# A change to a kernel

A Trainium2 kernel in Tile. Each change is traced through the code before it is run; then its result is given, and at the end why.

## The inputs

From the reference program:

~~~python
kernel_name = 'mk_xattn_seq_d4_seqx_r4_3fb1d8'
~~~

The reference program's inputs, by name, type and shape:

~~~text
x: float32 [16, 100, 512]
ctx_2048: float32 [16, 361, 512]
mask_Bx1xSxS2_ff0: float32 [16, 1, 100, 361]
mask_BxS2_bf1: bool [16, 361]
L0_xattn_Wq: float32 [512, 512]
L0_xattn_bq: float32 [512]
L0_xattn_Wk: float32 [512, 128]
L0_xattn_bk: float32 [128]
L0_xattn_Wv: float32 [512, 128]
L0_xattn_bv: float32 [128]
L0_xattn_Wo: float32 [512, 512]
L0_xattn_bo: float32 [512]
L0_xattn_gamma: float32 [512]
L0_xattn_beta: float32 [512]
L1_xattn_ln1_w: float32 [512]
L1_xattn_ln1_b: float32 [512]
L1_xattn_ln2_w: float32 [512]
L1_xattn_ln2_b: float32 [512]
L1_xattn_maa_x: float32 [512]
L1_xattn_maa_w1: float32 [512, 160]
L1_xattn_maa_w2: float32 [5, 32, 512]
L1_xattn_maa_stack: float32 [1, 5, 512]
L1_xattn_time_decay: float32 [512]
L1_xattn_td_w1: float32 [512, 64]
L1_xattn_td_w2: float32 [64, 512]
L1_xattn_u: float32 [32, 16, 1]
L1_xattn_Wr: float32 [512, 512]
L1_xattn_Wk: float32 [512, 512]
L1_xattn_Wv: float32 [512, 512]
L1_xattn_Wg: float32 [512, 512]
L1_xattn_Wo: float32 [512, 512]
L1_xattn_gn_w: float32 [512]
L1_xattn_gn_b: float32 [512]
L1_xattn_ffn_maa_k: float32 [512]
L1_xattn_ffn_maa_r: float32 [512]
L1_xattn_Wfk: float32 [512, 512]
L1_xattn_Wfr: float32 [512, 512]
L1_xattn_Wfv: float32 [512, 512]
L2_xattn_ln1_w: float32 [512]
L2_xattn_ln1_b: float32 [512]
L2_xattn_q_w: float32 [512, 512]
L2_xattn_q_b: float32 [512]
L2_xattn_k_w: float32 [512, 512]
L2_xattn_k_b: float32 [512]
L2_xattn_v_w: float32 [512, 512]
L2_xattn_v_b: float32 [512]
L2_xattn_cproj_w: float32 [512, 512]
L2_xattn_cproj_b: float32 [512]
L2_xattn_ln2_w: float32 [512]
L2_xattn_ln2_b: float32 [512]
L2_xattn_fc_w: float32 [512, 2048]
L2_xattn_fc_b: float32 [2048]
L2_xattn_proj_w: float32 [2048, 512]
L2_xattn_proj_b: float32 [512]
L3_xattn_ln1_w: float32 [512]
L3_xattn_ln1_b: float32 [512]
L3_xattn_ln2_w: float32 [512]
L3_xattn_ln2_b: float32 [512]
L3_xattn_maa_x: float32 [512]
L3_xattn_maa_w1: float32 [512, 160]
L3_xattn_maa_w2: float32 [5, 32, 512]
L3_xattn_maa_stack: float32 [1, 5, 512]
L3_xattn_time_decay: float32 [512]
L3_xattn_td_w1: float32 [512, 64]
L3_xattn_td_w2: float32 [64, 512]
L3_xattn_u: float32 [32, 16, 1]
L3_xattn_Wr: float32 [512, 512]
L3_xattn_Wk: float32 [512, 512]
L3_xattn_Wv: float32 [512, 512]
L3_xattn_Wg: float32 [512, 512]
L3_xattn_Wo: float32 [512, 512]
L3_xattn_gn_w: float32 [512]
L3_xattn_gn_b: float32 [512]
L3_xattn_ffn_maa_k: float32 [512]
L3_xattn_ffn_maa_r: float32 [512]
L3_xattn_Wfk: float32 [512, 512]
L3_xattn_Wfr: float32 [512, 512]
L3_xattn_Wfv: float32 [512, 512]
~~~

## The kernel

This version passes the check below. Parts that the changes do not touch are left out, as marked.

~~~python
from contextlib import ExitStack
from itertools import cycle
import concourse.bass as bass
import concourse.tile as tile
from concourse import mybir
from concourse.masks import make_identity
from concourse._compat import with_exitstack
F32 = mybir.dt.float32
U8 = mybir.dt.uint8
AF = mybir.ActivationFunctionType
ALU = mybir.AluOpType
AX = mybir.AxisListType
B, L, E, S2 = 16, 100, 512, 361
NC = E // 128
G = 4
NG = B // G
T = G * L
# ... lines 18 to 27 left out
def xattn_sequence(ctx: ExitStack, tc: tile.TileContext, d: dict, out: bass.AP):
    nc = tc.nc
    PSUM = bass.MemoryType.PSUM
    const = ctx.enter_context(tc.tile_pool(name="const", bufs=1))
    xpool = ctx.enter_context(tc.tile_pool(name="xres", bufs=1))
    wring = ctx.enter_context(tc.tile_pool(name="wring", bufs=5))
    def psum_bank(es, name, bufs):
        pool = es.enter_context(tc.tile_pool(name=name, bufs=bufs, space=PSUM))
        return lambda n: pool.tile([128, 512], F32, tag="mm", name=n)
# ... lines 37 to 56 left out
    def mm(**kw):
        pin(nc.tensor.matmul(**kw))
    def turn(out, in_, ident):
        pin(nc.tensor.transpose(out, in_, ident))
    def project_pinned(ps, lhs, rhs, n=NC):
        for c in range(n):
            mm(out=ps, lhsT=lhs(c), rhs=rhs(c), start=(c == 0), stop=(c == n - 1))
    class Filler:
        def __init__(self):
            self.pieces, self.later, self.open, self.closed, self.slot = [], [], None, None, 0
        def add(self, us, slot, fn, then=None, delay=1, chain=None):
# ... lines 68 to 107 left out
        def carry(self, slots):
            self.pieces = [(us, s - slots, *rest) for us, s, *rest in self.pieces]
            self.later = [(s - slots, fn) for s, fn in self.later]
            self.closed = None if self.closed is None else self.closed - slots
# ... lines 112 to 115 left out
    class Slots:
        def __init__(self, banks):
            self.now, self.due, self.turns, self.readers = 0, {}, cycle(banks), {}
        def defer(self, k, fn):
            todo = [fn]
            once = lambda: todo and todo.pop()()
            self.due.setdefault(self.now + k, []).append(once)
            return once
        def begin(self):
            for fn in self.due.pop(self.now, []):
                fn()
        def bank(self):
            t = next(self.turns)
            self.readers.pop(id(t), lambda: None)()
            return t
        def read_later(self, bank, fn):
            once = self.readers[id(bank)] = self.defer(1, fn)
            return once
    ident = const.tile([128, 128], F32, name="ident")
    make_identity(nc, ident)
# ... lines 136 to 138 left out
    nc.vector.tensor_reduce(heads8, ident.rearrange("p (h j) -> p h j", j=16), AX.X, ALU.add)
    xb = [xpool.tile([L, E], F32, tag=f"x{b}", name=f"x{b}") for b in range(B)]
    def ln_stats(pool, rows, eps, name, vector=nc.vector, gpsimd=nc.gpsimd):
        n = len(rows)
# ... lines 143 to 145 left out
        for i, row in enumerate(rows):
            st = pool.tile([L, 6], F32, tag="st", name=f"st_{name}_{i}")
            vector.bn_stats(out=st, in_=row)
            vector.bn_aggr(out=mv[:, i, :], in_=st)
        gpsimd.tensor_scalar(ve, mv[:, :, 1], eps, None, ALU.add)
        gpsimd.tensor_tensor(rstd, ve, mhalf[:L, :n], ALU.pow)
        return mv, rstd
    def ln_to_channels(pool, g, w, bb, dst, eps, name, bank):
        rows = [xb[g * G + i] for i in range(G)]
        mv, rstd = ln_stats(pool, rows, eps, name)
        xn = []
        for i in range(G):
            t = pool.tile([L, E], F32, tag="xn", bufs=G + 1, name=f"xn_{name}_{i}")
            nc.vector.tensor_scalar(
                t, rows[i], mv[:, i, 0:1], rstd[:, i : i + 1], ALU.subtract, ALU.mult
            )
            xn.append(t)
        for c in range(NC):
            ps = bank(f"lnT_{name}_{c}")
            for i in range(G):
                nc.tensor.transpose(
                    ps[:, i * L : (i + 1) * L], xn[i][:, c * 128 : (c + 1) * 128], ident[:L, :L]
# ... lines 168 to 172 left out
    def layer0(next_weights):
        with ExitStack() as es:
            one = es.enter_context(tc.tile_pool(name="l0_one", bufs=1))
# ... lines 176 to 184 left out
            rows = one.tile([L, 3, E], F32, name="l0_rows")
# ... lines 186 to 188 left out
            i32 = ident.rearrange("p (r s) -> p s r", s=32)
# ... lines 190 to 193 left out
            nms = [one.tile([L, 4, 128], F32, name=f"nm{i}") for i in range(2)]
# ... lines 195 to 211 left out
            def chain(fill, us, slot, ps, lhs, rhs, then, n=NC, delay=1):
                bank_of = []
                key = object()
                def step(c):
                    if c == 0:
                        bank_of.append(ps())
                    mm(out=bank_of[0][1], lhsT=lhs(c), rhs=rhs(c), start=(c == 0), stop=(c == n - 1))
# ... lines 219 to 253 left out
            def values(fill, b, slot=0):
                vb = []
                key = object()
                def step(j):
                    if j == 0:
                        vb.append(bank(f"v_{b}"))
                    k0 = KEYS[j][0]
                    project_pinned(
                        vb[0][:KW, j * 128 : (j + 1) * 128],
                        lambda c: live[b]["ct"][:, c, k0 : k0 + KW], lambda c: wv[:, c, :],
                    )
                def then():
                    v = vb[0][:KW, : 3 * 128].rearrange("p (j r h s) -> p h j r s", j=3, h=2, s=16)
# ... lines 267 to 271 left out
            def turn_mask(fill, b, slot=0):
                mt = []
                def step():
                    mt.append(bank(f"mT_{b}"))
                    for j, (k0, _) in enumerate(KEYS):
                        turn(mt[0][:KW, j * L : (j + 1) * L], live[b]["mask"][:, k0 : k0 + KW], ident[:L, :L])
# ... lines 278 to 282 left out
            def maxima(b, x):
                par, q = x // 4, x % 4
                mask, kz = live[b]["mask"], live[b]["kz"]
                nm, qz = nms[b % 2], qzs[b // G]
                sl = slice(b % G * L, (b % G + 1) * L)
                ss = [score() for r in range(4)]
                for r in BURST:
                    rs = slice(32 * r, 32 * r + 32)
                    mm(
                        out=ss[r][:L, :S2], lhsT=qz[rs, q, sl], rhs=kz[rs, par, :],
                        start=True, stop=True,
                    )
                for r in range(4):
                    junk = two.tile([L, S2], F32, tag="junk", bufs=1, name=f"junk_{b}_{par}_{q}_{r}")
                    col = 32 * r + par
                    vector.tensor_tensor_reduce(
                        out=junk, in0=ss[r][:L, :S2], in1=mask, scale=-1.0, scalar=FLT_MAX,
                        op0=ALU.add, op1=ALU.min, accum_out=nm[:, q, col : col + 1],
                    )
            def turn_maxima(b):
                ps = bank(f"nmT_{b}")
                for q in BURST:
                    turn(ps[:, q * L : (q + 1) * L], nms[b % 2][:, q, :], ident[:L, :L])
# ... lines 306 to 308 left out
            def weights(fill, b, k):
# ... lines 310 to 312 left out
                sl = slice(b % G * L, (b % G + 1) * L)
                pt = t["pt"][k] = two.tile([KW, 4, T], F32, tag="pt", bufs=7, name=f"pt0_{b}_{k}")
                st = [score() for r in range(4)]
                for r in BURST:
                    rs = slice(32 * r, 32 * r + 32)
                    mm(
                        out=st[r][:KW, :T], lhsT=t["kz"][rs, par, k0 : k0 + KW],
                        rhs=qzs[b // G][rs, :, sl], start=True, stop=False,
                    )
                for r in range(4):
                    rs = slice(32 * r, 32 * r + 32)
                    mm(
                        out=st[r][:KW, :T], lhsT=msel[rs, par, :], rhs=t["nx"][rs, :],
                        start=False, stop=True,
                    )
                for r in range(4):
                    vector.tensor_tensor(
                        pt[:, r, :].rearrange("p (q t) -> p q t", t=L),
                        st[r][:KW, :T].rearrange("p (q t) -> p q t", t=L),
                        t["maskT"][:, j, None, :].to_broadcast([KW, 4, L]), ALU.add,
# ... lines 333 to 343 left out
            def attend(fill, b, k, slot):
                par, j = k // 3, k % 3
                n = KEYS[j][1]
                def step():
                    if k == 0:
                        live[b]["acc"] = ps_acc.tile([128, 512], F32, tag="acc", name=f"acc_{b}")
                    for r in range(4):
                        rs = slice(32 * r, 32 * r + 32)
                        mm(
                            out=live[b]["acc"][rs, :T], lhsT=vzs[b % 2][:n, j, par, rs],
# ... lines 354 to 356 left out
            def sums(fill, b, par, slot):
                def step(q):
                    for r in range(4):
                        rs = slice(32 * r, 32 * r + 32)
                        mm(
                            out=live[b]["acc"][rs, T : T + L], lhsT=osel[:, 4 * par + q, :],
# ... lines 363 to 375 left out
            def divide(fill, b, slot):
                rb = []
                def step():
                    rb.append(bank(f"rb_{b}"))
                    for q in range(4):
                        mm(
# ... lines 382 to 384 left out
                def then():
                    y = live[b]["y"]
                    vector.tensor_tensor(y, rb[0][:, :T], y, ALU.mult)
                fill.add(1.0, slot, step, then, 1, object())
            def output(fill, b, slot):
# ... lines 390 to 398 left out
                def scaled():
                    v, mv, rstd = st["v"], st["mv"], st["rstd"]
                    vector.tensor_scalar(
                        v, v, mv[:, 0, 0:1], rstd[:, 0:1], ALU.subtract, ALU.mult
                    )
                    gpsimd.tensor_tensor(v, v, rows[:, 1, :], ALU.mult)
                    gpsimd.tensor_tensor(xb[b], v, rows[:, 2, :], ALU.add)
# ... lines 406 to 418 left out
            nc.sync.dma_start(out=rows, in_=d["L0_rows"].partition_broadcast(L))
            h8 = heads8.rearrange("p (r two) -> p two r", two=2)
            vector.tensor_reduce(par01, h8, AX.X, ALU.add)
            vector.tensor_scalar(bqs, bq, 0.25, None, ALU.mult)
            vector.tensor_scalar(kb, par01, bk, None, ALU.mult)
            m2 = one.tile([128, 2], F32, name="l0_m2")
            vector.tensor_reduce(m2, i32[:, 0:2, :], AX.X, ALU.add)
            vector.tensor_copy(msel, m2[:, :, None].to_broadcast([128, 2, KW]))
            for t in nms + vzs + [osel]:
                gpsimd.memset(t, 0.0)
            for i in range(8):
                gpsimd.memset(osel[:, i, i : i + 1], 1.0)
                vector.tensor_copy(
                    rsel[:, i % 4, :].rearrange("p (r h c) -> p h r c", h=2, c=16)[:, i // 4],
                    i32[:, i, :, None].to_broadcast([128, 4, 16]),
# ... lines 434 to 451 left out
            project_pinned(ps[:L, :], lambda q: bv.to_broadcast([128, L]), lambda q: wo[:, q, :])
            vector.tensor_tensor(rows[:, 0, :], ps[:L, :], rows[:, 0, :], ALU.add)
            ORDER = ["S0", "S1", "T0", "S2", "T1", "S3", "T2", "S4", "T3", "S5", "T4", "S6", "T5", "S7"]
            for b in range(B):
# ... lines 456 to 461 left out
                gpsimd.tensor_tensor(xb[b], xb[b], rows[:, 0, :], ALU.add)
# ... lines 463 to 480 left out
                if bi < 3 and g + 1 < NG:
                    for q in ((0, 1), (2,), (3,))[bi]:
                        queries(fill, g + 1, q, 4)
                share = fill.total() / len(ORDER)
                due = 0.0
                for slot, (kind, i) in enumerate(ORDER):
                    fill.slot = slot
                    if kind == "T":
                        weights(fill, b, int(i))
                    elif more:
                        maxima(b + 1, int(i))
                    if slot == 0:
                        fill.close()
                        turn_maxima(b)
                    due = fill.run(slot, due + share)
                fill.carry(len(ORDER))
                if b == 1:
                    next_weights()
            attend(fill, B - 1, 5, 0)
            sums(fill, B - 1, 0, 0)
            sums(fill, B - 1, 1, 0)
            divide(fill, B - 1, 1)
            output(fill, B - 1, 2)
            for slot in range(8):
                fill.run(slot, 100.0)
            fill.drain()
    def rwkv_vecs(pool, n):
        t = pool.tile([128, len(RWKV_VECS), NC], F32, tag="vec", name=f"vec_{n}")
        nc.sync.dma_start(out=t, in_=d[f"L{n}_vec"])
        return {k: t[:, i, :] for i, k in enumerate(RWKV_VECS)}
    def rwkv(n, ws, next_weights, last):
        with ExitStack() as es:
            one = es.enter_context(tc.tile_pool(name=f"l{n}a_one", bufs=1))
            two = es.enter_context(tc.tile_pool(name=f"l{n}a_two", bufs=2))
            dram = es.enter_context(
# ... lines 516 to 524 stand in the diff
            w2a = one.tile([128, E], F32, name="maa_w2a")
            nc.sync.dma_start(out=w2a, in_=d[f"L{n}_maa_w2"][0:128, :])
            w2b = one.tile([96, E], F32, name="td_maa_w2")
            nc.sync.dma_start(out=w2b[:64], in_=d[f"L{n}_td_w2"])
            nc.sync.dma_start(out=w2b[64:], in_=d[f"L{n}_maa_w2"][128:160, :])
            td1 = one.tile([128, NC, 64], F32, name="td_w1")
            nc.sync.dma_start(out=td1, in_=d[f"L{n}_td_w1"].rearrange("(c p) n -> p c n", p=128))
            st01 = one.tile([128, NC, B, 2], F32, name="st01")
            nc.sync.dma_start(out=st01, in_=d["st01"])
            s0 = two.tile([128, NC, B, 16], F32, tag="xm", bufs=3, name="s0")
            nc.sync.dma_start(out=s0, in_=d["s0"])
            for k in ("Wk", "Wv", "Wr", "Wg", "Wo"):
                if k not in ws:
                    ws[k] = load_w(d[f"L{n}_{k}"], f"l{n}_{k}")
            gwb = one.tile([128, 2, NC], F32, name="gwb")
            nc.vector.tensor_scalar(gwb[:, 0, :], vec["gn_w"], 0.5, None, ALU.mult)
            nc.vector.tensor_scalar(gwb[:, 1, :], vec["gn_b"], 0.5, None, ALU.mult)
            eps = one.tile([128, 1], F32, name="eps")
            nc.gpsimd.memset(eps, 1e-5)
            ones = one.tile([128, 128], F32, name="ones")
            nc.vector.tensor_copy(
                ones.rearrange("p (h i) -> p h i", i=16),
                heads8[:, :, None].to_broadcast([128, 8, 16]),
            )
            mean = one.tile([128, 128], F32, name="mean")
# ... lines 550 to 563 stand in the diff
            gat = one.tile([128, 4, 32], F32, name="gat")
            nc.gpsimd.memset(gat, 0.0)
            for jg in range(4):
                nc.vector.tensor_copy(
                    gat[:, jg, :].rearrange("p (h g q) -> p g q h", g=4, q=4)[:, jg],
                    heads8.rearrange("p (q h) -> p q h", h=2),
                )
                nc.vector.tensor_tensor(
                    gat[:, jg, :].rearrange("p (h j) -> p h j", j=16),
                    gat[:, jg, :].rearrange("p (h j) -> p h j", j=16),
                    share[:, :, None].to_broadcast([128, 2, 16]), ALU.add,
                )
            s0r = one.tile([128, 4, NC, 4, B], F32, name="s0r")
            for r in range(4):
                rs = slice(32 * r, 32 * r + 32)
                ps = slots.bank()
                for c in range(NC):
                    for jq in range(4):
                        mm(
                            out=ps[32 * jq : 32 * jq + 32, c * 64 : (c + 1) * 64], lhsT=ident[rs, rs],
                            rhs=s0[rs, c].rearrange("p b (g q) -> p q g b", q=4)[:, jq],
                            start=True, stop=True,
                        )
                scalar.copy(s0r[:, r].rearrange("p c g b -> p (c g b)"), ps[:, : NC * 64])
            steps = lambda t: t.rearrange("p (b t) -> p b t", t=L)
            stage = lambda name: two.tile([128, 512], F32, tag="stage", bufs=6, name=name)
            put = {}
            pieces = []
            begun = []
            added = {g: [] for g in range(NG)}
            cm = {}
            nws = {}
            def following(u):
                return next(
# ... lines 598 to 605 left out
            def through(tag):
                while any(p[3] == tag for p in pieces):
                    take(following(1 << 20))
            def ln_apply(st, rows, xn, nm):
                def root():
                    ve = two.tile([L, G], F32, tag="ve", name=f"ve_{nm}")
                    rstd = st["rstd"] = two.tile([L, G], F32, tag="rstd", name=f"rstd_{nm}")
                    shift = st["shift"] = two.tile([L, G], F32, tag="shift", name=f"shift_{nm}")
                    gpsimd.tensor_scalar(ve, st["mv"][:, :, 1], 1e-5, None, ALU.add)
                    gpsimd.tensor_tensor(rstd, ve, mhalf[:L, :G], ALU.pow)
                    gpsimd.tensor_tensor(ve, st["mv"][:, :, 0], rstd, ALU.mult)
                    gpsimd.tensor_scalar(shift, ve, -1.0, None, ALU.mult)
                def normed(i):
                    t = stage(f"xn_{nm}_{i}")
                    scalar.activation(
                        t[:L, :], rows[i], AF.Identity, bias=st["shift"][:, i : i + 1],
                        scale=st["rstd"][:, i : i + 1],
                    )
                    xn.append(t)
                return root, normed
            def chain(us, slot, tag, before, ps, lhs, rhs, read):
                bank = []
                def half(i):
                    if i == 0:
                        for fn in before:
                            fn()
                        bank.append(slots.bank())
                        begun.append(second)
                    else:
                        begun.clear()
                    for c in (2 * i, 2 * i + 1):
                        mm(out=ps(bank[0]), lhsT=lhs(c), rhs=rhs(c), start=(c == 0), stop=(c == NC - 1))
                    if i:
                        read(bank[0])
# ... lines 640 to 653 stand in the diff
                xa = lambda c: st["ext"][:, c, :, 1 : L + 1]
                def stats(i):
                    if i == 0:
                        st["mv"] = two.tile([L, G, 2], F32, tag="mv", name=f"mv_a{nm}")
                    bn = two.tile([L, 6], F32, tag="st", name=f"st_a{nm}_{i}")
                    vector.bn_stats(out=bn, in_=rows[i])
                    vector.bn_aggr(out=st["mv"][:, i, :], in_=bn)
                def tiles():
                    if "ext" not in st:
                        st["ext"] = two.tile([128, NC, G, L + 1], F32, tag="ext", bufs=1, name=f"ext_{nm}")
                        gpsimd.tensor_copy(st["ext"][:, :, :, 0], st01[:, :, g * G : (g + 1) * G, 1])
                        st["sx"] = two.tile([128, NC, T], F32, tag="sx", bufs=1, name=f"sx_{nm}")
                        st["xm"] = two.tile([128, NC, T], F32, tag="xm", bufs=3, name=f"xm_{nm}")
                        st["z0"] = two.tile([128, T], F32, tag="z0", bufs=1, name=f"z0_{nm}")
                        st["tz"] = two.tile([96, T], F32, tag="tz", bufs=1, name=f"tz_{nm}")
                root, normed = ln_apply(st, rows, xn, f"a{nm}")
                def turned(c):
                    tiles()
                    ps = slots.bank()
                    for i in range(G):
                        turn(
                            ps[:, i * L : (i + 1) * L], xn[i][:L, c * 128 : (c + 1) * 128], ident[:L, :L]
                        )
                    scalar.activation(
                        xa(c), steps(ps[:, :T]), AF.Identity,
                        bias=vec["ln1_b"][:, c : c + 1], scale=vec["ln1_w"][:, c : c + 1],
                    )
                    sx = st["sx"]
                    gpsimd.tensor_tensor(
                        steps(sx[:, c, :]), st["ext"][:, c, :, 0:L], xa(c), ALU.subtract
                    )
                    def mix_x():
                        t = two.tile([128, T], F32, tag="tm", bufs=4, name=f"sm_{nm}_{c}")
                        scalar.mul(t, sx[:, c, :], vec["maa_x"][:, c : c + 1])
                        gpsimd.tensor_tensor(steps(st["xm"][:, c, :]), steps(t), xa(c), ALU.add)
                    soon.append(slots.defer(1, mix_x))
                def inner(lo, hi):
                    p0, z = (0, "z0") if lo == 0 else (64, "tz")
                    rs = slice(p0, p0 + hi - lo)
                    chain(
                        2.7, late, None, soon, lambda ps: ps[rs, :T], lambda c: w1[:, c, lo:hi],
                        lambda c: st["xm"][:, c, :],
                        lambda ps: scalar.activation(st[z][rs, :], ps[rs, :T], AF.Tanh),
                    )
                def mixed(f, c):
                    if c == 0:
                        xj[f] = two.tile([128, NC, T], F32, tag="xm", bufs=3, name=f"xj_{nm}_{f}")
                    ps = slots.bank()
                    cols = slice(c * 128, (c + 1) * 128)
                    rs = slice(32 * f, 32 * f + 32) if f < 4 else slice(64, 96)
                    w, z = (w2a, st["z0"]) if f < 4 else (w2b, st["tz"])
                    mm(out=ps[:, :T], lhsT=w[rs, cols], rhs=z[rs, :], start=True, stop=True)
                    def read():
                        tm = two.tile([128, T], F32, tag="tm", bufs=4, name=f"tm_{nm}_{f}_{c}")
                        vector.scalar_tensor_tensor(
                            tm, ps[:, :T], vec[f"stack{f}"][:, c : c + 1], st["sx"][:, c, :], ALU.add, ALU.mult
                        )
                        gpsimd.tensor_tensor(steps(xj[f][:, c, :]), steps(tm), xa(c), ALU.add)
                    mixes[f].append(slots.read_later(ps, read))
                def linear(f, w, co, read, tag):
                    before = mixes[f] if f >= 0 else soon
                    x = lambda c: xj[f][:, c, :] if f >= 0 else st["xm"][:, c, :]
                    chain(2.7, late, tag, before, lambda ps: ps[:, :T],
                          lambda c: w[:, c, co * 128 : (co + 1) * 128], x, read)
                def plain(f, w, t, co):
                    def read(ps):
                        out = stage(f"{t}_{nm}_{co}")
# ... lines 721 to 729 left out
                def decay(co):
                    ps = slots.bank()
                    mm(
# ... lines 733 to 735 left out
                    ew = two.tile([128, T], F32, tag="tm", bufs=4, name=f"ew_{nm}_{co}")
# ... lines 737 to 739 left out
                    wd = stage(f"wd_{nm}_{co}")[:, :T]
                    gpsimd.memset(steps(wd)[:, :, 0:1], 0.0)
                    scalar.activation(steps(wd)[:, :, 1:L], steps(ew)[:, :, 0 : L - 1], AF.Exp, scale=-1.0)
                    store("w", co, wd)
                def gate(co):
                    def read(ps):
                        th = two.tile([128, T], F32, tag="tm", bufs=4, name=f"th_{nm}_{co}")
                        scalar.activation(th, ps[:, :T], AF.Tanh, scale=0.5)
                        def product():
                            g2 = stage(f"g2_{nm}_{co}")[:, :T]
                            vector.scalar_tensor_tensor(g2, th, 1.0, ps[:, :T], ALU.add, ALU.mult)
                            store("g", co, g2)
                        slots.read_later(ps, product)
# ... lines 753 to 787 left out
            def channels(g, slot):
                nm = f"{n}b_{g}"
                st, xn, soon = {}, [], []
                def stats(i):
                    if i == 0:
                        for fn in added[g]:
                            fn()
                        st["mv"] = two.tile([L, G, 2], F32, tag="mv", name=f"mv_{nm}")
                    bn = two.tile([L, 6], F32, tag="st", name=f"st_{nm}_{i}")
                    vector.bn_stats(out=bn, in_=xb[g * G + i])
                    vector.bn_aggr(out=st["mv"][:, i, :], in_=bn)
                def turned(c):
                    if c == 0:
                        st["ext"] = two.tile([128, NC, G, L + 1], F32, tag="ext", bufs=1, name=f"ext_{nm}")
                        gpsimd.tensor_copy(st["ext"][:, :, :, 0], st01[:, :, g * G : (g + 1) * G, 0])
                        st["sx"] = two.tile([128, NC, T], F32, tag="sx", bufs=1, name=f"sx_{nm}")
                        for k in ("xk", "xr"):
                            st[k] = two.tile([128, NC, T], F32, tag="xm", bufs=3, name=f"{k}_{nm}")
                    ps = slots.bank()
                    for i in range(G):
                        turn(ps[:, i * L : (i + 1) * L], xn[i][:L, c * 128 : (c + 1) * 128], ident[:L, :L])
                    xc = st["ext"][:, c, :, 1 : L + 1]
                    scalar.activation(
                        xc, steps(ps[:, :T]), AF.Identity,
                        bias=vec["ln2_b"][:, c : c + 1], scale=vec["ln2_w"][:, c : c + 1],
                    )
                    gpsimd.tensor_tensor(
                        steps(st["sx"][:, c, :]), st["ext"][:, c, :, 0:L], xc, ALU.subtract
                    )
                    def mix():
                        for k, m in (("xk", "ffn_maa_k"), ("xr", "ffn_maa_r")):
                            t = two.tile([128, T], F32, tag="tm", bufs=4, name=f"m{k}_{nm}_{c}")
                            scalar.mul(t, st["sx"][:, c, :], vec[m][:, c : c + 1])
                            gpsimd.tensor_tensor(steps(st[k][:, c, :]), steps(t), xc, ALU.add)
                    soon.append(slots.defer(1, mix))
# ... lines 823 to 829 stand in the diff
                    chain(
                        2.7, slot, None, soon, lambda ps: ps[:, :T],
                        lambda c: cm["Wfk"][:, c, co * 128 : (co + 1) * 128], lambda c: st["xk"][:, c, :], read,
                    )
                def gates_of(i):
                    def read(ps):
                        st[i] = stage(f"th_{nm}_{i}")[:L, :]
                        scalar.activation(st[i], ps[:L, :], AF.Tanh, scale=0.5)
                    chain(
                        3.45, slot, None, [], lambda ps: ps[:L, :],
                        lambda c: st["xr"][:, c, i * L : (i + 1) * L], lambda c: cm["Wfr"][:, c, :], read,
                    )
                def values(i):
                    b = g * G + i
                    def read(ps):
                        def add():
                            th = st[i]
                            vector.scalar_tensor_tensor(th, th, 1.0, ps[:L, :], ALU.add, ALU.mult)
                            vector.scalar_tensor_tensor(xb[b], th, 0.5, xb[b], ALU.mult, ALU.add)
                            if last:
                                nc.sync.dma_start(out=out[b], in_=xb[b])
                        slots.read_later(ps, add)
                    chain(
                        3.45, slot, None, [], lambda ps: ps[:L, :],
                        lambda c: st["kk"][:, c, i * L : (i + 1) * L], lambda c: cm["Wfv"][:, c, :], read,
                    )
                def written(fn):
                    rest, pieces[:] = pieces[:], []
                    fn()
                    got, pieces[:] = pieces[:], rest
                    return got
                some = lambda fn, n: written(lambda: [piece(0.01, lambda i=i: fn(i), slot) for i in range(n)])
                root, normed = ln_apply(st, [xb[g * G + i] for i in range(G)], xn, nm)
                return {
                    "stats": some(stats, G) + written(lambda: piece(0.01, root, slot)),
                    "normed": some(normed, G),
                    "turned": written(lambda: [piece(0.45, lambda c=c: turned(c), slot) for c in range(NC)]),
                    "first": written(lambda: [keys(co) for co in range(NC)] + [gates_of(0), values(0)]),
                    "second": written(lambda: [gates_of(1), values(1), gates_of(2), gates_of(3)]),
                    "third": written(lambda: values(2)),
                    "fourth": written(lambda: values(3)),
                }
            def channel_stream(groups, slot):
                got = []
                parts = [channels(g, slot) for g in groups]
                for k in ("stats", "normed", "turned"):
                    got += parts[0][k]
                for p, q in zip(parts, parts[1:] + [{"stats": [], "normed": [], "turned": []}]):
                    got += p["first"] + q["stats"] + p["second"] + q["normed"]
                    got += p["third"] + q["turned"] + p["fourth"]
                return got
            chunks = {}
            products = {}
            def enter(C):
                g, c = C // NC, C % NC
                through(("in", g))
# ... lines 886 to 892 stand in the diff
                rep = chunks[C]["rep"][rp] = {}
                for t in ("k", "w", "r"):
                    rep[t] = two.tile([128, 2, T], F32, tag=f"{t}rep", bufs=3, name=f"{t}r_{n}_{C}_{rp}")
# ... lines 896 to 902 stand in the diff
                if part == 0:
                    t["rk"] = two.tile([128, T], F32, tag="rk", bufs=1, name=f"rk_{n}_{C}")
                    scalar.mul(t["k"], t["k"], vec["u"][:, c : c + 1])
                    gpsimd.tensor_tensor(t["rk"], t["r"], t["k"], ALU.mult)
                elif part == 1:
                    ps = slots.bank()
                    mm(out=ps[:, :T], lhsT=ones, rhs=t["rk"], start=True, stop=True)
                    t["bonus"] = slots.read_later(
                        ps, lambda: vector.tensor_tensor(t["rk"], ps[:, :T], t["v"], ALU.mult)
                    )
                else:
                    t["bonus"]()
                    for r in range(4):
                        rs = slice(32 * r, 32 * r + 32)
# ... lines 917 to 938 stand in the diff
                    ALU.mult,
                )
# ... lines 941 to 951 stand in the diff
                for r in range(4):
                    mm(
                        out=acc[32 * r : 32 * r + 32, :T], lhsT=gat[:, jg, :],
                        rhs=products[2 * p + r // 2][:, r % 2, :], start=False, stop=(jg == 3),
                    )
                for u in (2 * p, 2 * p + 1):
                    del products[u]
                if jg == 3:
                    norm(C)
            def norm(C):
                t, c = chunks[C], C % NC
                og = t["og"] = two.tile([128, T], F32, tag="og", bufs=1, name=f"og_{n}_{C}")
                sq = two.tile([128, T], F32, tag="sq", bufs=1, name=f"sq_{n}_{C}")
                scalar.copy(og, acc[:, :T])
                scalar.activation(sq, acc[:, :T], AF.Square)
                def variance():
                    ps = slots.bank()
                    mm(out=ps[:, :T], lhsT=mean, rhs=sq, start=True, stop=True)
                    scalar.activation(sq, ps[:, :T], AF.Ln, bias=eps, scale=1.0)
                    scalar.activation(sq, sq, AF.Exp, scale=-0.5)
                def scaled():
                    scalar.activation(
                        og, og, AF.Identity, bias=gwb[:, 1, c : c + 1], scale=gwb[:, 0, c : c + 1]
                    )
                parts = (
                    variance, lambda: gpsimd.tensor_tensor(og, og, sq, ALU.mult), scaled,
                    lambda: gpsimd.tensor_tensor(t["g"], t["g"], og, ALU.mult),
                )
                t["norm"] = [slots.defer(2 + i, fn) for i, fn in enumerate(parts)]
            def gates(C):
                g, c = C // NC, C % NC
# ... lines 983 to 989 stand in the diff
                for i in range(G):
                    x = xb[g * G + i]
                    def read(ps, x=x):
                        added[g].append(
                            slots.read_later(ps, lambda: vector.tensor_tensor(x, ps[:L, :], x, ALU.add))
                        )
                    chain(
                        3.45, slot, ("wo", g), before, lambda ps: ps[:L, :],
                        lambda c, i=i: chunks[NC * g + c]["g"][:, i * L : (i + 1) * L],
                        lambda c: ws["Wo"][:, c, :], read,
                    )
                pieces.extend(rest)
            UNITS = 32 * NG
            u, due = -42, 0.0
            while u < UNITS + 6 or pieces or slots.due:
                slots.now = u
                g = (u + 10) // 32
                if u % 32 == 22 and g + 1 < NG:
                    projections(g + 1, u + 7)
                elif u % 32 == 22 and g + 1 == NG:
                    pieces.extend(channel_stream(range(NG - 1), u + 7))
                elif u % 32 == 0 and u > 0:
                    if u == UNITS:
                        for i in range(len(pieces) - 4, len(pieces)):
                            pieces[i] = (pieces[i][0], u + 8, *pieces[i][2:])
                        rest = channel_stream([NG - 1], u + 8)
                        pieces[len(pieces) - 4 : len(pieces) - 4] = rest[: G + 1]
                        pieces.extend(rest[G + 1 :])
                    output(g - 1, u + 7)
                if u == UNITS - 32 - 3:
                    cm.update(load(n, "Wfk", "Wfr", "Wfv"))
# ... lines 1021 to 1028 stand in the diff
                if unit:
                    scan(u)
                C, at = u // 8 + 1, u % 8
                if 0 <= C < NC * NG:
                    if at == 4:
                        enter(C)
                    elif at == 6:
                        repeat(C, 1)
                        bonus(C, 0)
                    elif at == 7:
                        bonus(C, 1)
                C = u // 8
                if 0 <= C < NC * NG and at == 2:
                    bonus(C, 2)
                if 0 < C <= NC * NG and at == 4:
                    gates(C - 1)
                if u % 2 and 0 <= (u - 3) // 2 < UNITS // 2:
                    gather((u - 3) // 2)
                due = min(due, 0.0) + (2.5 if 0 <= u < 29 else 2.95 if u < UNITS - 32 else 3.9)
                due -= 0.45 * (u % 2) + 0.7 * (at in (2, 7)) if unit else 0.0
                for p in [p for p in pieces if p[0] == 0 and p[1] <= u]:
                    take(p)
                while due > 0:
                    p = following(u)
                    if p is None:
                        break
                    due -= take(p)
                u += 1
            return nws
    def l2_vecs(pool):
        t = pool.tile([128, len(L2_VECS), NC], F32, tag="vec2", name="vec2")
        nc.sync.dma_start(out=t, in_=d["L2_vec"])
        return {k: t[:, i, :] for i, k in enumerate(L2_VECS)}
    def layer2_attention(ws, next_weights):
        with ExitStack() as es:
            one = es.enter_context(tc.tile_pool(name="l2a_one", bufs=1))
# ... lines 1065 to 1081 left out
            for i in range(2):
                nm = one.tile([L, NC, 128], F32, name=f"nm2_{i}")
                nc.gpsimd.memset(nm, 0.0)
                nms.append(nm)
# ... lines 1086 to 1095 left out
            def normed(g):
                rows = [xb[g * G + i] for i in range(G)]
                mv, rstd = ln_stats(two, rows, 1e-5, f"l2a_{g}")
                xn = []
                for i in range(G):
                    t = two.tile([L, E], F32, tag="xn", bufs=G, name=f"xn_l2a_{g}_{i}")
                    nc.vector.tensor_scalar(
                        t, rows[i], mv[:, i, 0:1], rstd[:, i : i + 1], ALU.subtract, ALU.mult
# ... lines 1104 to 1106 left out
            def turn_rows(g, c):
                xn, yT = yTs[g]
                ps = bank(f"lnT_l2a_{g}_{c}")
                for i in range(G):
                    turn(
                        ps[:, i * L : (i + 1) * L], xn[i][:, c * 128 : (c + 1) * 128], ident[:L, :L]
# ... lines 1113 to 1117 left out
            def queries(g, co):
# ... lines 1119 to 1125 left out
                nc.vector.tensor_scalar(
                    qTs[g][:, co, :], ps[:, :T], vec["q_b"][:, co : co + 1], scale, ALU.add, ALU.mult
                )
            def masks(b):
# ... lines 1130 to 1132 left out
                nc.vector.tensor_reduce(some[:, 0:1], m8, AX.X, ALU.max)
                nc.vector.tensor_scalar(some[:, 1:2], some[:, 0:1], FLT_MAX, None, ALU.mult)
                t["mask"] = two.tile([L, S2], F32, tag="mask", name=f"mask2_{b}")
                nc.vector.tensor_scalar(
                    t["mask"], m8[:L], 1.0, some[:L, 1:2], ALU.subtract, ALU.mult
                )
                t["kmask"] = two.tile([KW, 3], F32, tag="kmask", bufs=3, name=f"kmask_{b}")
                nc.vector.tensor_scalar(
                    t["kmask"], m8T[:, :, b], 1.0, some[:KW, 1:2], ALU.subtract, ALU.mult
                )
                t["kbias"] = two.tile([128, NC], F32, tag="kbias", name=f"kbias_{b}")
                nc.vector.tensor_scalar(t["kbias"], vec["k_b"], some[:, 0:1], None, ALU.mult)
# ... lines 1145 to 1166 left out
            def maxima(b, c):
                t, qT = live[b], qTs[b // G]
                sl = slice(b % G * L, (b % G + 1) * L)
                ss = [score() for r in range(4)]
                for r in BURST:
                    rs = slice(32 * r, 32 * r + 32)
                    mm(
                        out=ss[r][:L, :S2], lhsT=qT[rs, c, sl], rhs=t["kT"][rs, c, :],
# ... lines 1175 to 1183 left out
            def turn_maxima(b):
                ps = misc(f"nmT2_{b}")
                for c in BURST:
                    turn(ps[:, c * L : (c + 1) * L], nms[b % 2][:, c, :], ident[:L, :L])
                live[b]["nx"] = two.tile([128, T], F32, tag="nx", bufs=1, name=f"nx_{b}")
                nc.scalar.copy(live[b]["nx"], ps[:, :T])
            def weights(b, j):
                t, qT = live[b], qTs[b // G]
                k0 = KEYS[j][0]
                sl = slice(b % G * L, (b % G + 1) * L)
                st = [score() for r in range(4)]
                for r in BURST:
                    rs = slice(32 * r, 32 * r + 32)
                    mm(out=st[r][:KW, :T], lhsT=ones[rs, :], rhs=t["nx"][rs, :], start=True, stop=False)
                for c in range(NC):
                    for r in range(4):
                        rs = slice(32 * r, 32 * r + 32)
                        mm(
                            out=st[r][:KW, c * L : (c + 1) * L], lhsT=t["kT"][rs, c, k0 : k0 + KW],
                            rhs=qT[rs, c, sl], start=False, stop=(c == NC - 1),
# ... lines 1204 to 1216 left out
            def attend(b):
                t = live[b]
                acc = t["acc"] = ps_acc.tile([128, 512], F32, tag="acc", name=f"av2_{b}")
                for c in range(NC):
                    for j, (_, n) in enumerate(KEYS):
                        for r in range(4):
                            h0 = 32 * r
                            mm(
# ... lines 1225 to 1229 left out
            def divide(b):
                t = live[b]
                sm = misc(f"sum2_{b}")
                for r in range(4):
                    mm(
# ... lines 1235 to 1239 left out
                nc.vector.tensor_tensor(y, t["acc"][:, :T], y, ALU.mult)
# ... lines 1241 to 1252 left out
            for j, (k0, _) in enumerate(KEYS):
                turn(ps[:KW, j * B : (j + 1) * B], mfr[:, k0 : k0 + KW], ident[:B, :B])
# ... lines 1255 to 1270 left out
            project_pinned(
                ps[:L, :], lambda c: vec["v_b"][:, c : c + 1].to_broadcast([128, L]),
# ... lines 1273 to 1323 left out
    def layer2_ffn(fc, next_weights):
        with ExitStack() as es:
            one = es.enter_context(tc.tile_pool(name="l2b_one", bufs=1))
# ... lines 1327 to 1375 left out
def kernel(**inputs):
# ... lines 1377 to 1381 left out
    def chunks(v):
# ... lines 1383 to 1398 left out
    a["L0_vec"] = np.concatenate([bq, chunks(get(p + "bk")), chunks(get(p + "bv"))], axis=1)
    a["L0_rows"] = np.stack([get(p + "bo"), get(p + "gamma"), get(p + "beta")])
    for n in (1, 3):
# ... lines 1402 to 1408 left out
        a[f"L{n}_vec"] = np.stack(
            [
                chunks(stack[0, int(k[5:])] if k.startswith("stack") else get(p + k).reshape(E))
# ... lines 1412 to 1418 left out
    a["L2_vec"] = np.stack([chunks(get(p + k)) for k in L2_VECS], axis=1)
    a["L2_fc_b"] = chunks(get(p + "fc_b"))
# ... lines 1421 to 1431 left out
~~~

## The check

Each version is built for the chip and then run in the instruction-level simulator with its race detector on. The run must end, and the outputs must be finite and agree with the reference within bounds. A version can fail by a data race, a semaphore race, a deadlock, NaN or inf, wrong values, a read of memory that it has not written, or a refusal by the build. The simulator fills memory that was never written with NaN and refuses most reads of bytes that still belong to an earlier tile. Tile gives a tile its slot at its first write; tiles of one tag take their slots in the order in which the code first writes them, while other ready work may be reordered; a deadlock over slots is found when the kernel is built.

## Change 1, to the kernel above

~~~diff
--- before.py
+++ after.py
@@ -516,9 +516,8 @@
                 tc.tile_pool(name=f"l{n}a_dram", bufs=2, space=bass.MemoryType.DRAM)
             )
             psum = es.enter_context(tc.tile_pool(name=f"l{n}a_ps", bufs=1, space=PSUM))
-            vbs = [psum.tile([128, 2, 512], F32, name=f"vb{i}") for i in range(2)]
             acc = psum.tile([128, 512], F32, name="acc")
-            slots = Slots([psum.tile([128, 512], F32, name=f"mm{i}") for i in range(3)])
+            slots = Slots([psum.tile([128, 512], F32, name=f"mm{i}") for i in range(7)])
             vec = rwkv_vecs(one, n)
             w1 = one.tile([128, NC, 160], F32, name="maa_w1")
             nc.sync.dma_start(out=w1, in_=d[f"L{n}_maa_w1"].rearrange("(c p) n -> p c n", p=128))
@@ -550,14 +549,6 @@
             nc.vector.tensor_scalar(mean, ones, 1.0 / 16, None, ALU.mult)
             center = one.tile([128, 128], F32, name="center")
             nc.vector.tensor_tensor(center, ident, mean, ALU.subtract)
-            fold = one.tile([128, 32], F32, name="fold")
-            nc.vector.tensor_reduce(fold, ident.rearrange("p (r s) -> p s r", s=32), AX.X, ALU.add)
-            sel = one.tile([128, 16, 32], F32, name="sel")
-            for j in range(16):
-                nc.vector.tensor_copy(
-                    sel[:, j, :].rearrange("p (h i) -> p h i", i=16),
-                    fold.rearrange("p (h j) -> p h j", j=16)[:, :, j : j + 1].to_broadcast([128, 2, 16]),
-                )
             share = one.tile([128, 2], F32, name="share")
             nc.vector.tensor_reduce(share, heads8.rearrange("p (q h) -> p h q", h=2), AX.X, ALU.add)
             nc.vector.tensor_scalar(share, share, -1.0 / 16, None, ALU.mult)
@@ -640,14 +631,23 @@
                 second = lambda: half(1)
                 piece(us / 2, lambda: half(0), slot, tag)
                 piece(us / 2, second, slot, tag)
+            def in_rows(g, t, c):
+                if t == "v":
+                    n0 = 1 + c * 128 * T
+                    rows = put[g]["v"][n0 : n0 + 128 * T].rearrange("(p r t) -> p r t", r=4, t=T)
+                else:
+                    rows = put[g][t][c]
+                return rows.rearrange("p r t -> r p t")
             def projections(g, base):
                 nm = f"{n}_{g}"
                 to = put[g] = {
-                    t: dram.tile([NC, 4, 32, T], F32, tag=t, name=f"d{t}_{nm}")
-                    for t in ("k", "v", "r", "w", "g")
+                    t: dram.tile([NC, 32, 4, T], F32, tag=t, name=f"d{t}_{nm}")
+                    for t in ("k", "r", "w", "g")
                 }
+                to["v"] = dram.tile([NC * 128 * T + 1], F32, tag="v", name=f"dv_{nm}")
+                nc.sync.dma_start(out=to["v"][0:1].rearrange("(p t) -> p t", t=1), in_=eps[0:1, :])
                 def store(t, c, tile):
-                    nc.scalar.dma_start(out=to[t][c].rearrange("r p t -> (r p) t"), in_=tile)
+                    nc.scalar.dma_start(out=in_rows(g, t, c), in_=tile)
                 rows = [xb[g * G + i] for i in range(G)]
                 st, xn, xj = {}, [], {}
                 soon, mixes = [], {f: [] for f in range(5)}
@@ -823,7 +823,7 @@
                 def keys(co):
                     def read(ps):
                         if co == 0:
-                            st["kk"] = two.tile([128, NC, T], F32, tag="kk", bufs=1, name=f"kk_{nm}")
+                            st["kk"] = two.tile([128, NC, T], F32, tag="xm", bufs=3, name=f"kk_{nm}")
                         rl = two.tile([128, T], F32, tag="tm", bufs=4, name=f"rl_{nm}_{co}")
                         scalar.activation(rl, ps[:, :T], AF.Relu)
                         scalar.activation(st["kk"][:, co, :], rl, AF.Square)
@@ -886,7 +886,7 @@
                 t = chunks[C] = {"rep": {}}
                 for k, bufs in (("v", 2), ("k", 1), ("r", 1)):
                     t[k] = two.tile([128, T], F32, tag=f"{k}c", bufs=bufs, name=f"{k}c_{n}_{C}")
-                    nc.sync.dma_start(out=t[k], in_=put[g][k][c].rearrange("r p t -> (r p) t"))
+                    nc.sync.dma_start(out=t[k], in_=in_rows(g, k, c))
                 repeat(C, 0)
             def repeat(C, rp):
                 g, c = C // NC, C % NC
@@ -896,7 +896,7 @@
                     for jq in range(4):
                         nc.sync.dma_start(
                             out=rep[t][32 * jq : 32 * jq + 32],
-                            in_=put[g][t][c, 2 * rp : 2 * rp + 2].rearrange("r p t -> p r t"),
+                            in_=put[g][t][c, :, 2 * rp : 2 * rp + 2, :],
                         )
             def bonus(C, part):
                 t, c = chunks[C], C % NC
@@ -917,22 +917,29 @@
                         mm(out=acc[rs, :T], lhsT=center[:, rs], rhs=t["rk"], start=True, stop=False)
             def where(u):
                 return u // 8, u % 8 // 2, u % 2
-            def spread(u):
+            def fetch(u):
                 C, jg, rp = where(u)
-                p4 = vbs[u % 2][:, :, :T].rearrange("p r (b t) -> p r b t", t=L)
-                for i in range(2):
-                    rs = slice(64 * rp + 32 * i, 64 * rp + 32 * i + 32)
-                    mm(
-                        out=p4[:, i, :, 1:L], lhsT=sel[rs, 4 * jg : 4 * jg + 4, :].rearrange("p q m -> p (q m)"),
-                        rhs=steps(chunks[C]["v"][rs, :])[:, :, 0 : L - 1], start=True, stop=True,
-                    )
+                g, c = C // NC, C % NC
+                a = products[u] = two.tile([128, 2, T], F32, tag="a", bufs=6, name=f"a_{n}_{u}")
+                v = put[g]["v"]
+                for jq in range(4):
+                    n0 = ((c * 32 + 4 * jg + jq) * 4 + 2 * rp) * T
+                    nc.sync.dma_start(
+                        out=a[32 * jq : 32 * jq + 32],
+                        in_=bass.AP(
+                            v.tensor, v.offset + n0, [[64 * T, 2], [0, 16], [1, 2 * T]]
+                        ),
+                    )
+            def first(u):
+                C, jg, rp = where(u)
                 g = C // NC
                 scalar.copy(
-                    p4[:, :, :, 0], s0r[:, 2 * rp : 2 * rp + 2, C % NC, jg, g * G : (g + 1) * G]
+                    products[u].rearrange("p r (b t) -> p r b t", t=L)[:, :, :, 0],
+                    s0r[:, 2 * rp : 2 * rp + 2, C % NC, jg, g * G : (g + 1) * G],
                 )
             def product(u):
                 C, jg, rp = where(u)
-                p4 = vbs[u % 2][:, :, :T].rearrange("p r (b t) -> p r b t", t=L)
+                p4 = products[u].rearrange("p r (b t) -> p r b t", t=L)
                 vector.tensor_tensor(
                     p4[:, :, :, 1:L], p4[:, :, :, 1:L],
                     chunks[C]["rep"][rp]["k"].rearrange("p r (b t) -> p r b t", t=L)[:, :, :, 0 : L - 1],
@@ -941,11 +948,9 @@
             def scan(u):
                 C, jg, rp = where(u)
                 rep = chunks[C]["rep"][rp]
-                a = products[u] = two.tile([128, 2, T], F32, tag="a", bufs=4, name=f"a_{n}_{u}")
+                a = products[u]
                 for i in range(2):
-                    vector.tensor_tensor_scan(
-                        a[:, i, :], rep["w"][:, i, :], vbs[u % 2][:, i, :T], 0.0, ALU.mult, ALU.add
-                    )
+                    vector.tensor_tensor_scan(a[:, i, :], rep["w"][:, i, :], a[:, i, :], 0.0, ALU.mult, ALU.add)
                 gpsimd.tensor_tensor(a, a, rep["r"], ALU.mult)
             def gather(p):
                 C, jg = p // 4, p % 4
@@ -983,7 +988,7 @@
                 if c == 0 and g:
                     through(("wo", g - 1))
                 chunks[C]["g"] = two.tile([128, T], F32, tag="gc", bufs=5, name=f"gc_{n}_{C}")
-                nc.sync.dma_start(out=chunks[C]["g"], in_=put[g]["g"][c].rearrange("r p t -> (r p) t"))
+                nc.sync.dma_start(out=chunks[C]["g"], in_=in_rows(g, "g", c))
             def output(g, slot):
                 rest, pieces[:] = pieces[:], []
                 before = [lambda: [fn() for c in range(NC) for fn in chunks[NC * g + c]["norm"]]]
@@ -1021,8 +1026,10 @@
                 if u >= UNITS and not nws and not any(p[3] == ("wo", NG - 1) for p in pieces):
                     nws.update(next_weights())
                 unit = 0 <= u < UNITS
+                if 0 <= u + 2 < UNITS:
+                    fetch(u + 2)
                 if 0 <= u + 1 < UNITS:
-                    spread(u + 1)
+                    first(u + 1)
                 if unit:
                     product(u)
                 slots.begin()
~~~

### Trace

1. Hunks in order.
- H1: PSUM tiles `vb0`, `vb1` (2 banks each) go; `Slots` grows from 3 to 7 banks.
- H2: `fold` and `sel` go.
- H3: new `in_rows`; DRAM k, r, w, g become `[NC, 32, 4, T]`; DRAM v becomes flat, `NC*128*T + 1` elements, element 0 written from `eps`; `store` writes through `in_rows`.
- H4: `kk` moves from tag "kk" (bufs 1) to tag "xm" (bufs 3).
- H5: `enter` loads v, k, r through `in_rows`.
- H6: `repeat` indexes the new layout.
- H7: `spread` is replaced by `fetch` (four DMAs into `a`, tag "a", bufs 6) and `first`; `product` works on `a`.
- H8: `scan` runs in place on `a`.
- H9: `gates` loads g through `in_rows`.
- H10: the loop calls `fetch(u + 2)`, `first(u + 1)`.

2. PSUM: before 4 + 1 + 3 = 8 banks, after 1 + 7 = 8. `sel` is read only by the removed `spread`, `fold` only by `sel`. A cycle of 7 banks reuses each bank later, and `bank()` still runs a pending reader first.

3. SBUF per partition: `kk` frees 6400 B, `sel` 2048 B, `fold` 128 B. Tag "a" adds 2 × 3200 = 6400 B. The net is 2176 B less.

4. Store layout. SBUF partition P = 32r + p. `in_rows` gives `r p t`, shape [4, 32, 400], over memory `p r t`; element order matches the [128, 400] tile. For v the address is 1 + c·128T + (4p + r)T + t. Loads in `enter` and `gates` use the same view. `repeat` takes `[c, :, 2rp:2rp+2, :]`, shape [32, 2, T], which is the old `p r t`. The two DMA sides have different shapes with equal counts; the Trainium skill does not say whether the builder accepts that. The `eps` DMA is 1 × 1 and follows `memset(eps, 1e-5)`.

5. Does `fetch` deliver what `spread` did? Old: `sel[P, j, (h i)]` = 1 where P mod 32 = 16h + j. Output partition 32q + 16h + i received v at channel 32r + 16h + 4jg + q, r = 2rp + i', shifted one step right. New: `n0 = ((c*32 + 4jg + jq)*4 + 2rp)*T`, so p = 4jg + jq, r = 2rp. Step `64*T` adds 16 to p (h), `[0, 16]` repeats over i, `[1, 2T]` covers r and r + 1. The missing +1 gives the shift: `a[.., t]` = v[t−1]. These agree. The Trainium skill page "DMA: Bandwidth & Descriptors" allows a repeated source. Top address: c=3, jg=3, jq=3, rp=1 gives n0 = 446T, plus 64T + 2T − 1 = 512T − 1, inside 512T + 1.

6. Are all bytes read written? Position t=0 reads element n0, one before the row. For c=0, jg=0, jq=0, rp=0 that is element 0, written from `eps`. For c>0 it is the last element of chunk c−1. `fetch(u+2)` for chunk C first runs at u = 8C − 2, `enter(C)` at 8C − 4, and `enter` calls `through(("in", g))`. First trip: u=−4 enter(0), u=−2 fetch(0). The tagging of the v stores is left out; the printed `enter` reads `put[g]["v"]` right after `through`, and chunk c−1 was entered eight units earlier. Every byte read is stored before.

7. `first(u+1)` overwrites t=0 of each of the four sequences with `s0r`, a trip after the fetch; Tile orders the write after the DMA. `product` multiplies columns 1:L by k[0:L−1], now SBUF × SBUF, both starting at partition 0. `scan` has output equal to its second input at the same offsets, each element read before it is written. The hand-built AP keeps `v.tensor`, so the dependency on the stores can be tracked; the Trainium skill does not say how.

8. Slots of tag "a". At trip u, `fetch(u+2)` is written. `gather((u-3)//2)` runs at odd u and reads units u−3, u−2. At u=3, before gather(0): a0..a4 exist, fetch(5) makes six. At u=4: a2..a5 plus a6, five. At u=5: a2..a7, six. Six slots suffice. Without Tile waiting on later code, for the slots of "a" the sync queue only waits on earlier gathers.

9. Slots of tag "xm" with `kk`. Stream order in `channel_stream`: parts[0] stats, normed, turned; then first(p), q.stats, second(p), q.normed, third(p), q.turned, fourth(p). For p=0, q=1:
- turned(0) writes xk0, xr0 via `mix` (deferred, forced by `soon` before keys).
- keys(0) writes kk0: three live. xk0 has its last reader in keys(3), inside "first".
- xr0 is last read by `gates_of(3)` in "second".
- kk0 is read by values(0..3); values(3) is "fourth".
- q.turned writes xk1 and xr1: live kk0, xk1, xr1, three.
- fourth(0) frees kk0; first(1) keys(0) then writes kk1: xk1, xr1, kk1.
Three slots cover this when the channel stream is alone.

10. Does anything else of tag "xm" overlap? `s0` is consumed at the start. `xm` and `xj` belong to `projections(g+1)`. With `g = (u + 10)//32`, u % 32 == 22 gives: u=−42 (−42 mod 32 = 22), g=−1, projections(0); u=−10, projections(1); u=22, projections(2); u=54, g=2, projections(3); u=86, g=3, channel stream of groups 0..2 appended to `pieces` with slot 93. Pieces of projections(3) were queued 32 units earlier, and `enter(12)` at u=92 runs `through(("in", 3))`, before slot 93. The xj tiles are therefore traced with their readers before xk0. Even a leftover xj would have been tight in the old code only against xk, xr; here `kk0` comes later still.

11. The join at u=128. `rest = channel_stream([3])`; its first G+1 = 5 pieces (stats) go before the last 4 pieces, the others after. values(i) is two pieces, so for the final part p=2 with empty q the last four are third and fourth. Then normed(3), turned(3), first(3): kk2 is finished before xk3 is written, and kk3 joins xk3, xr3. `output(3)` puts its Wo chains in front, without tag "xm". Three live at most.

12. Is a slot wait placed ahead of its releaser on one engine? kk1's first write is ScalarE's Square after keys(0) matmuls; it needs kk0's slot, released by the values(3) matmuls earlier on TensorE, and MATMULs start and complete in program order per the Trainium skill page "TensorE: Matmul & The Clock Gate". xk1's write needs xk0's slot, read in "first". `following` might take pieces out of list order; its lines are left out, and all these pieces carry the same slot. No cycle appears in the printed lines.

13. Weighing. Banks, space, indices and slot counts hold. The remaining risks are builder acceptance of the mismatched DMA shapes and the hand-built AP, then the exact fit of three "xm" slots. The riskiest new access is the read of element n0 in `fetch`, closed by the `eps` DMA to `to["v"][0:1]` and by `first` overwriting that column. The forecast is a pass.

Verdict before the run: it passes the check (chance of passing: 66 in 100).

### Result

The version passed the check.

## Why change 1 passed

A near version produced NaN or inf:

~~~text
NonfiniteError: dv_1_0_5428 has 16 nan elements, 0.0625%
~~~

From that version to this one:

~~~diff
--- before.py
+++ after.py
@@ -646,4 +646,5 @@
                 }
                 to["v"] = dram.tile([NC * 128 * T + 1], F32, tag="v", name=f"dv_{nm}")
+                nc.sync.dma_start(out=to["v"][0:1].rearrange("(p t) -> p t", t=1), in_=eps[0:1, :])
                 def store(t, c, tile):
                     nc.scalar.dma_start(out=in_rows(g, t, c), in_=tile)
~~~

The weakest place is the shifted read in `fetch`. `in_rows` stores v from `n0 = 1 + c * 128 * T`, while `fetch` reads from `n0 = ((c * 32 + 4 * jg + jq) * 4 + 2 * rp) * T` without the 1, so column t of `a` holds v[t−1]. With c, jg, jq and rp all 0 the read starts at element 0 of `to["v"]`, which no `store` writes.

The line `nc.sync.dma_start(out=to["v"][0:1].rearrange("(p t) -> p t", t=1), in_=eps[0:1, :])` writes it. The near version lacks that line and failed with `dv_1_0_5428 has 16 nan elements, 0.0625%`. The name fits `dv_{nm}` for layer 1, group 0. The message names no instruction, but the counts point to that first `fetch` DMA: its pattern covers 2 × 16 × 800 = 25600 elements, `[0, 16]` repeats element 0 sixteen times, and 16/25600 = 0.0625%.

The rule comes from the check and the message: never-written memory holds NaN, and a NaN on the way can fail the run, as it did here. That `first` overwrites column 0 before any arithmetic uses it did not save the near version. Every other column-0 source is an element that `store` wrote. Neither version was run on a chip.

The trace in hindsight. Step 6 decided it: element 0 is the one address `store` misses, and the `eps` DMA writes it. Step 13 also credits `first` with closing that read; the near version keeps `first` and still failed, so the `eps` DMA alone closes it.

Step 12 is true in "xk1's write needs xk0's slot" but incomplete: kk0 takes the third slot, so xr1 needs xr0's, freed only after `gates_of(3)` in "second"; the step omits that wait, though step 9 counts it.

Steps 6, 10 and 12 rested on left-out lines (store tags, `following`). The run settles, for the build and simulator only, the DMA shapes, the hand-built AP and the fit of "xm" and "a".

To carry over. When a DMA reads a DRAM staging tensor one element early to obtain a shift, check that the pad element is written before the first such read, even where a later instruction overwrites that column.
